# A change to a kernel

A Trainium2 kernel in raw Bass. Each change is traced through the code before it is run; then its result is given, and at the end why.

## The inputs

The reference program's inputs, by name, type and shape:

~~~text
x: float32 [16, 256, 512]
ctx_1024: float32 [16, 256, 512]
g_xattn: float32 [1]
g_ffn: float32 [1]
L0_xattn_igate_w: float32 [8, 1536]
L0_xattn_igate_b: float32 [8]
L0_xattn_fgate_w: float32 [8, 1536]
L0_xattn_fgate_b: float32 [8]
L0_xattn_ln_scale: float32 [512]
L0_ffn_router_w: float32 [16, 512]
L0_ffn_expert_gate: float32 [16, 512, 256]
L0_ffn_expert_up: float32 [16, 512, 256]
L0_ffn_expert_down: float32 [16, 256, 512]
L0_ffn_shared_gate: float32 [512, 512]
L0_ffn_shared_up: float32 [512, 512]
L0_ffn_shared_down: float32 [512, 512]
~~~

## The kernel

This version passes the check below. Parts that the changes do not touch are left out, as marked.

~~~python
from contextlib import ExitStack
import concourse.bass as bass
from concourse import mybir
F32 = mybir.dt.float32
BF16 = mybir.dt.bfloat16
I32 = mybir.dt.int32
U32 = mybir.dt.uint32
ALU = mybir.AluOpType
ACT = mybir.ActivationFunctionType
AX_X = mybir.AxisListType.X
P = 128
B, S, D = 16, 256, 512
NH, DH = 8, 64
E, I = 16, 256
IS = 512
FG = 32
TOPK = 2
T = B * S
ST = S // P
NT = T // P
DC = D // P
IC = I // P
SC = IS // P
LN_EPS = 1e-5
NORM_EPS = 1e-6
QK_SCALE = DH ** -0.5
MASK = 1e30
CAP = T + P
DUMP = E * CAP
TILES = (T * TOPK + E * (P - 1)) // P
TILES += TILES % 2
RING = 4
XRING = 4
TRI = S + P
VW = DH + 1
class Event:
    def __init__(self, sem, per=1, start=0):
        self.sem, self.per, self.start = sem, per, start
    def upto(self, n, k=None):
        value = n * self.per + (self.per if k is None else k)
        if isinstance(value, int) and value <= 0:
            return 0
        return value + self.start
class Item:
    def __init__(self, i, offset):
        self.i, self.offset = i, offset
        self.n = i * 2 + offset
        self.half = i + offset // 2
        self.par = offset % 2
    def __add__(self, k):
        return Item(self.i, self.offset + k)
def flamingo_kernel(nc, x, ctx_in, g_xattn, g_ffn, igate_w, igate_b, fgate_w, fgate_b, ln_scale,
# ... lines 53 to 57 left out
    routed_x = nc.dram_tensor("routed_x", (DUMP + P, D), F32).ap()
    routed_y = nc.dram_tensor("routed_y", (TILES * P, D), F32).ap()
    with ExitStack() as stack:
        def sb(name, shape, dt=F32):
            return stack.enter_context(nc.sbuf_tensor(name, shape, dt))
        def event(name, per=1, start=0):
            return Event(stack.enter_context(nc.semaphore(name)), per, start)
        bank = [stack.enter_context(nc.psum_tensor(f"bank{n}", [P, 512], F32)) for n in range(8)]
        TP, SM, MB, QK, HO, FF = bank[0], bank[1], bank[2:4], bank[4:6], bank[6], bank[7]
# ... lines 67 to 84 left out
        EW = DC * 2 * I + IC * D
# ... lines 86 to 150 left out
        sh_actT = sb("sh_actT", [P, SC, S])
        base_out = sb("base_out", [P, NT, D])
        all_hot = sb("all_hot", [P, B, ST * TOPK, E], BF16)
        all_slot = sb("all_slot", [P, B, ST * TOPK])
# ... lines 155 to 181 left out
        weights_in = event("weights_in", 16)
        pool_const = event("pool_const")
        stood = event("stood")
        act_const = event("act_const")
# ... lines 186 to 268 left out
        N_SMALL = 8
        N_SHARED = 3
        def apart(eng):
            eng.sem_inc(stood.sem, 1)
        block = stack.enter_context(nc.Block())
        @block.sync
        def _(sp):
            def load_x(b):
                sp.dma_start(base_out[:, bass.ds(b.n * ST, ST), :],
                             x_tok[bass.ds(b.n, 1)].rearrange("a p j d -> (a p) j d")).then_inc(x_in[b.par].sem, 16)
            def load_ctx(b):
                sp.dma_start(cs_in[:, b.par, :, :], c_tok[bass.ds(b.n, 1)].rearrange("a p j d -> (a p) j d")
                             ).then_inc(c_in[b.par].sem, 16)
            for n in range(2):
                load_x(Item(0, n))
                load_ctx(Item(0, n))
            with sp.Fori(0, (B - 2) // 2) as i:
                for u in range(2):
                    b = Item(i, 2 + u)
                    sp.wait_ge(ctxT_made.sem, ctxT_made.upto(b.n - 2))
                    apart(sp)
                    sp.wait_ge(v_made.sem, v_made.upto(b.n - 2))
                    apart(sp)
                    load_ctx(b)
                    sp.wait_ge(x_in[b.par].sem, x_in[b.par].upto(b.half - 1))
                    apart(sp)
                    load_x(b)
            def load_tile(n, k):
                row = sp.value_load(row_tab[0:1, bass.ds(n, 1)], min_val=0, max_val=DUMP)
                sp.dma_start(xt[:, k, :], routed_x[bass.ds(row, P), :]).then_inc(xt_in[k].sem, 16)
            sp.wait_ge(tables_made.sem, tables_made.upto(0))
            for par in range(2):
                sp.wait_ge(scattered[par].sem, scattered[par].upto(B // 2 - 1))
            sp.wait_ge(padded.sem, padded.upto(E))
            for n in range(XRING - 1):
                load_tile(n, n)
            def store_tile(t, par):
                sp.wait_ge(y_copied.sem, y_copied.upto(t))
                apart(sp)
                sp.dma_start(routed_y[bass.ds(t * P, P), :], y_out[:, par, :]).then_inc(y_stored[par].sem, 16)
            def turn(n, k, ahead=True):
                if ahead:
                    sp.wait_ge(xt_turned.sem, xt_turned.upto(n - 1))
                    apart(sp)
                    load_tile(n + XRING - 1, (k + XRING - 1) % XRING)
                store_tile(n, k % 2)
            turn(0, 0)
            turn(1, 1)
            turn(2, 2)
            turn(3, 3)
            with sp.Fori(0, (TILES - 2 * XRING) // XRING) as i:
                for k in range(XRING):
                    turn(i * XRING + XRING + k, k)
            for n in range(TILES - XRING, TILES):
                turn(n, n % XRING, n + XRING - 1 < TILES)
            with sp.Fori(0, NT // 4) as i:
                for k in range(4):
                    n = i * 4 + k
                    sp.wait_ge(fin_made.sem, fin_made.upto(n))
                    sp.dma_start(out_tok[bass.ds(n * P, P), :], fin[:, k, :]).then_inc(out_stored[k].sem, 16)
            for k in range(4):
                sp.wait_ge(out_stored[k].sem, out_stored[k].upto(NT // 4 - 1))
        @block.gpsimd
        def _(pool):
            g = nc.gpsimd
            made = [0]
            def const(ins):
                made[0] += 1
                ins.then_inc(pool_const.sem, 1)
            def settle():
                pool.wait_ge(pool_const.sem, made[0])
            def select(ap, fill, op, base, p_step, pattern):
                settle()
                const(g.affine_select(out=ap, in_=ap, compare_op=op, fill=fill, base=base,
                                      pattern=pattern, channel_multiplier=p_step))
            const(g.memset(ident[:], 0.0))
            const(g.memset(identb[:], 0.0))
            const(g.memset(one[:], 1.0))
            const(g.memset(gate_wT[:], 0.0))
            const(g.memset(key_max[:], 0.0))
            const(g.memset(before_b[:], 1.0))
            const(g.memset(ones_b[:], 1.0))
            const(g.memset(mask_b[:], 0.0))
            const(g.memset(head_sel[:], 0.0))
            const(g.memset(v_aug[:], 1.0))
            const(g.memset(taken[:], 0.0))
            const(g.memset(minus_half[:], -0.5))
            const(g.memset(max_parts[:], 0.0))
            select(ident[:], 1.0, ALU.not_equal, 0, 1, [[-1, P]])
            select(identb[:], 1.0, ALU.not_equal, 0, 1, [[-1, P]])
            select(before_b[:], 0.0, ALU.is_gt, 0, -1, [[1, P]])
            select(mask_b[:], MASK, ALU.is_ge, 0, -1, [[1, P]])
            for part in range(3):
                select(head_sel[:], 1.0, ALU.not_equal, -32 * part, 1, [[-1, NH], [0, P]])
            const(g.iota(expert_no[:], pattern=[[1, E]], base=0, channel_multiplier=0,
                         allow_small_or_imprecise_dtypes=True))
            const(g.iota(expert_row[:], pattern=[[CAP, E]], base=0, channel_multiplier=0,
                         allow_small_or_imprecise_dtypes=True))
            const(g.iota(part_no[:], pattern=[[0, 1]], base=0, channel_multiplier=1,
                         allow_small_or_imprecise_dtypes=True))
            assert made[0] == POOL_CONSTS
            settle()
            def load_expert(e, k):
                sides = (
                    (w_gu[:, k, :, 0:I], expert_gate, DC), (w_gu[:, k, :, I:2 * I], expert_up, DC),
                    (w_dn[:, k, :, :], expert_down, IC),
                )
                for to, of, c in sides:
                    src = of[bass.ds(e, 1)].rearrange("a (c p) i -> (a p) c i", p=P)
                    pool.dma_start(to, src).then_inc(expert_dma.sem, 16)
            for e in range(RING - 2):
                load_expert(e, e)
            def values(b):
                pool.wait_ge(c_in[b.par].sem, c_in[b.par].upto(b.half))
                pool.wait_ge(pv_made.sem, pv_made.upto(b.n - 2))
                apart(pool)
                g.tensor_copy(v_aug[:, b.par, :, :, 0:DH],
                              cs_in[:, b.par, :, :].rearrange("p j (h d) -> p j h d", h=NH)
                              ).then_inc(v_made.sem, 1)
            def scatter(b):
                pool.wait_ge(slots_made.sem, slots_made.upto(b.n))
                apart(pool)
                for j in range(ST):
                    for k in range(TOPK):
                        c = j * TOPK + k
                        pool.indirect_dma_start(
                            out=routed_x, in_=x2n[:, b.par, j, :], in_offset=None,
                            out_offset=bass.IndirectOffsetOnAxis(ap=slot_u[:, b.par, c:c + 1], axis=0),
                        ).then_inc(scattered[b.par].sem, 16)
            def rstd(b, made, var, to, told):
                pool.wait_ge(made.sem, made.upto(b.n))
                g.tensor_tensor(to[:, :], var[:, :], minus_half[:, :], ALU.pow).then_inc(told.sem, 1)
            def stats(b):
                rstd(b, ln_var_made, ln_var, ln_rstd, ln_rstd_made)
            def h_stats(b):
                rstd(b, h_var_made, h_var, h_rstd, h_rstd_made)
            def x2_stats(b):
                rstd(b, x2_var_made, x2_var, x2_rstd, x2_rstd_made)
            def step(t, front=True, attend=True, route=True, rest=True):
                F, A, G, H = t + 1, t, t + -1, t + -2
                if front:
                    stats(F)
                    values(F)
                if route:
                    x2_stats(G)
                if rest:
                    scatter(H)
                if attend:
                    h_stats(A)
            step(Item(0, -1), attend=False, route=False, rest=False)
            step(Item(0, 0), route=False, rest=False)
            step(Item(0, 1), rest=False)
            step(Item(0, 2))
            with pool.Fori(0, (B - 4) // 2) as i:
                step(Item(i, 3))
                step(Item(i, 4))
            step(Item(0, B - 1), front=False)
            step(Item(0, B), front=False, attend=False)
            step(Item(0, B + 1), front=False, attend=False, route=False)
            pool.wait_ge(pads_made.sem, pads_made.upto(0))
            for e in range(E):
                pool.indirect_dma_start(
                    out=routed_x, in_=zeros[:, :], in_offset=None,
                    out_offset=bass.IndirectOffsetOnAxis(ap=pad_u[:, e:e + 1], axis=0),
                ).then_inc(padded.sem, 16)
            pool.dma_start(routed_x[DUMP:DUMP + P, :], zeros[:, :]).then_inc(padded.sem, 16)
            pool.wait_ge(sh_down_made.sem, sh_down_made.upto(B - 1))
            for e in range(RING - 2, RING):
                load_expert(e, e)
            pool.wait_ge(expert_dma.sem, expert_dma.upto(RING - 1))
            pool.sem_inc(expert_in.sem, RING)
            pool.wait_ge(tables_made.sem, tables_made.upto(0))
            with pool.Fori(0, (E - RING) // RING) as i:
                for k in range(RING):
                    e = i * RING + RING + k
                    used = pool.value_load(first_tab[0:1, bass.ds(e - (RING - 1), 1)],
                                           min_val=0, max_val=TILES)
                    pool.wait_ge(y_made.sem, used + y_made.start)
                    load_expert(e, k)
                    pool.wait_ge(expert_dma.sem, expert_dma.upto(e))
                    pool.sem_inc(expert_in.sem, 1)
            for par in range(2):
                pool.wait_ge(y_stored[par].sem, y_stored[par].upto(TILES // 2 - 1))
            def gather(n, k):
                pool.wait_ge(y_at_made.sem, y_at_made.upto(n))
                apart(pool)
                for c in range(TOPK):
                    pool.indirect_dma_start(
                        out=y_in[:, k, c, :], in_=routed_y, out_offset=None,
                        in_offset=bass.IndirectOffsetOnAxis(ap=y_at[:, k, c:c + 1], axis=0),
                    ).then_inc(y_got[k].sem, 16)
# ... lines 460 to 466 left out
        def _(act):
# ... lines 468 to 484 left out
            def turn_out(j, to):
                return s.copy(to[:, :, j * P:(j + 1) * P], TP[:, :].rearrange("p (c t) -> p c t", c=DC))
            def turn_ctx(b, j):
                act.wait_ge(ctx_turned.sem, ctx_turned.upto(b.n, j + 1))
                act.wait_ge(qk_made.sem, qk_made.upto(b.n - 2))
                turn_out(j, ctxT[:, b.par]).then_inc(ctxT_made.sem, 1)
            def turn_x(b, j):
                act.wait_ge(xn_turned.sem, xn_turned.upto(b.n, j + 1))
                turn_out(j, xnT[:, b.par]).then_inc(xnT_made.sem, 1)
            def turn(b, j):
                act.wait_ge(x2_turned.sem, x2_turned.upto(b.n, j + 1))
                act.wait_ge(sh_made.sem, sh_made.upto(b.n - 1))
                turn_out(j, x2nT[:]).then_inc(x2nT_made.sem, 1)
            def log_gates(b):
                act.wait_ge(f_abs_made.sem, f_abs_made.upto(b.n))
                s.activation(f_row[FG:, :], f_row[FG:, :], ACT.Exp, scale=-1.0).then_inc(f_exp_made.sem, 1)
                act.wait_ge(f_exp_made.sem, f_exp_made.upto(b.n))
                s.activation(f_row[FG:, :], f_row[FG:, :], ACT.Ln, bias=1.0).then_inc(f_ln_made.sem, 1)
            def columns(b):
                act.wait_ge(key_made.sem, key_made.upto(b.n))
                act.wait_ge(heads_made.sem, heads_made.upto(b.n - 2))
                s.activation(norm_floor[:, b.par], max_log[:, :, :], ACT.Exp, scale=-1.0
                             ).then_inc(floor_made.sem, 1)
            def head(b, h):
                act.wait_ge(key_made.sem, key_made.upto(b.n))
                act.wait_ge(max_spread.sem, max_spread.upto(b.n, h + 1))
                act.wait_ge(c_made.sem, c_made.upto(b.n, h - 1))
                k = h % 2
                s.activation(decay[:, k, 0:S], MB[k][:, 0:S], ACT.Exp,
                             bias=key_log[:, b.par, 0, h:h + 1], scale=-1.0)
                s.activation(decay[:, k, S:TRI], MB[k][:, S:TRI], ACT.Exp,
                             bias=key_log[:, b.par, 1, h:h + 1], scale=-1.0).then_inc(decay_made.sem, 1)
            def top(b):
                act.wait_ge(gap_made.sem, gap_made.upto(b.n))
                s.activation(gap_exp[:, :], gap[:, :], ACT.Exp).then_inc(gap_exp_made.sem, 1)
            def shared(b, m):
                act.wait_ge(sh_made.sem, sh_made.upto(b.n, m + 1))
                act.wait_ge(sh_silu_made.sem, sh_silu_made.upto(b.n, m))
                s.activation(silu_t[:, :], FF[:, 0:S], ACT.Tanh, scale=0.5).then_inc(sh_tanh_made.sem, 1)
            def step(t, front=True, attend=True, route=True, rest=True):
                F, A, G, H = t + 1, t, t + -1, t + -2
# ... lines 526 to 532 left out
                    turn_ctx(F, 0)
                if rest:
                    shared(H, 3)
                if attend:
                    head(A, 2)
                if front:
                    turn_ctx(F, 1)
                if attend:
                    head(A, 3)
                if front:
                    turn_x(F, 0)
                if attend:
                    head(A, 4)
                if front:
                    turn_x(F, 1)
                if rest:
                    top(H)
                if attend:
                    head(A, 5)
                if route:
                    turn(G, 0)
                if attend:
                    head(A, 6)
                if route:
                    turn(G, 1)
                if front:
                    log_gates(F)
                if route:
                    shared(G, 0)
                if attend:
                    head(A, 7)
                if route:
                    shared(G, 1)
                if front:
                    columns(F)
            step(Item(0, -1), attend=False, route=False, rest=False)
            step(Item(0, 0), route=False, rest=False)
            step(Item(0, 1), rest=False)
            step(Item(0, 2))
            with act.Fori(0, (B - 4) // 2) as i:
                step(Item(i, 3))
                step(Item(i, 4))
            step(Item(0, B - 1), front=False)
            step(Item(0, B), front=False, attend=False)
            step(Item(0, B + 1), front=False, attend=False, route=False)
            def copy_x(t):
                act.wait_ge(xt_turned.sem, xt_turned.upto(t.n))
                s.copy(xtT[:, t.par, :], bank[t.par][:, :]).then_inc(xtT_made.sem, 1)
            def tanh_gate(t):
                act.wait_ge(gu_made.sem, gu_made.upto(t.n))
                s.activation(act_t[:, t.par, :], bank[2 + t.par][:, 0:I], ACT.Tanh, scale=0.5
                             ).then_inc(act_tanh_made.sem, 1)
            def copy_y(t):
                act.wait_ge(y_made.sem, y_made.upto(t.n))
                act.wait_ge(y_stored[t.par].sem, y_stored[t.par].upto(t.half - 1))
                s.copy(y_out[:, t.par, :], bank[5 + t.par][:, :]).then_inc(y_copied.sem, 1)
            def expert_step(t, ahead2=True, ahead1=True):
                if ahead2:
                    copy_x(t + 2)
                if ahead1:
                    tanh_gate(t + 1)
                copy_y(t)
            copy_x(Item(0, 0))
            copy_x(Item(0, 1))
            tanh_gate(Item(0, 0))
            expert_step(Item(0, 0))
            expert_step(Item(0, 1))
            with act.Fori(0, (TILES - 4) // 2) as i:
                expert_step(Item(i, 2))
                expert_step(Item(i, 3))
            expert_step(Item(0, TILES - 2), ahead2=False)
            expert_step(Item(0, TILES - 1), ahead2=False, ahead1=False)
        @block.tensor
        def _(pe):
            mm, tr = nc.tensor.matmul, nc.tensor.transpose
            pe.wait_ge(pool_const.sem, POOL_CONSTS)
            pe.wait_ge(small_in.sem, small_in.upto(N_SMALL - 1))
            for c in range(3 * DC):
                tr(SM[:, c * 16:(c + 1) * 16], gate_rows[:, c * P:(c + 1) * P], ident[0:2 * NH, 0:2 * NH])
            for c in range(DC):
                last = tr(SM[:, (3 * DC + c) * 16:(3 * DC + c + 1) * 16],
                          router_rows[:, c * P:(c + 1) * P], ident[0:E, 0:E])
            last.then_inc(wT_made.sem, 1)
            pe.wait_ge(wT_copied.sem, 5)
            def turn_tile(src):
                for c in range(DC):
                    last = tr(TP[:, c * P:(c + 1) * P], src[:, c * P:(c + 1) * P], ident[:, :])
                return last
            def turn(b, j, front):
                pe.wait_ge(x2n_made.sem, x2n_made.upto(b.n, j + 1))
                pe.wait_ge(x2nT_made.sem, x2nT_made.upto(b.n, j))
                if front:
                    pe.wait_ge(xnT_made.sem, xnT_made.upto(b.n + 2))
                else:
                    pe.wait_ge(xnT_made.sem, xnT_made.upto(B - 1))
                turn_tile(x2n[:, b.par, j, :]).then_inc(x2_turned.sem, 1)
            def turn_ctx(b, j):
                pe.wait_ge(c_in[b.par].sem, c_in[b.par].upto(b.half))
                pe.wait_ge(ctxT_made.sem, ctxT_made.upto(b.n, j))
                pe.wait_ge(xnT_made.sem, xnT_made.upto(b.n - 1))
                pe.wait_ge(x2nT_made.sem, x2nT_made.upto(b.n - 3))
                turn_tile(cs_in[:, b.par, j, :]).then_inc(ctx_turned.sem, 1)
            def turn_x(b, j):
                pe.wait_ge(xn_made.sem, xn_made.upto(b.n, j + 1))
                pe.wait_ge(ctxT_made.sem, ctxT_made.upto(b.n))
                pe.wait_ge(xnT_made.sem, xnT_made.upto(b.n, j))
                turn_tile(xn[:, j, :]).then_inc(xn_turned.sem, 1)
            def gates_pe(b):
                pe.wait_ge(xnT_made.sem, xnT_made.upto(b.n))
                pe.wait_ge(ctxT_made.sem, ctxT_made.upto(b.n))
                pe.wait_ge(key_made.sem, key_made.upto(b.n - 1))
                for c in range(2 * DC):
                    src = (xnT if c < DC else ctxT)[:, b.par, c % DC, :]
                    last = mm(SM[0:FG + NH, 0:S], gate_wT[:, c, :], src, start=(c == 0), stop=(c == 2 * DC - 1))
                last.then_inc(gates_made.sem, 1)
            def columns(b, route):
                pe.wait_ge(row_step.sem, row_step.upto(b.n, 5))
                if route:
                    pe.wait_ge(logits_made.sem, logits_made.upto(b.n - 2))
                else:
                    pe.wait_ge(gates_read.sem, gates_read.upto(b.n))
                apart(pe)
                for j in range(ST):
                    last = tr(row_columns[:, j, :], key_max[:, j * P:(j + 1) * P], ident[0:FG + NH, 0:FG + NH])
                last.then_inc(columns_turned.sem, 1)
            def head(b, h):
                k = h % 2
                rows = slice(DH * (h % 2), DH * (h % 2) + DH)
                c = h // 2
                pe.wait_ge(xnT_made.sem, xnT_made.upto(b.n))
                pe.wait_ge(ctxT_made.sem, ctxT_made.upto(b.n))
                pe.wait_ge(row_step.sem, row_step.upto(b.n))
                pe.wait_ge(c_made.sem, c_made.upto(b.n, h - 1))
                pe.wait_ge(decay_made.sem, decay_made.upto(b.n, h - 1))
                mm(QK[k][:, 0:S], ctxT[rows, b.par, c, 0:P], xnT[rows, b.par, c, 0:S],
                   start=True, stop=True)
                mm(QK[k][:, S:TRI], ctxT[rows, b.par, c, P:S], xnT[rows, b.par, c, P:S],
                   start=True, stop=True).then_inc(qk_made.sem, 1)
                for at, n in ((0, S), (S, P)):
                    mm(MB[k][:, at:at + n], head_sel[0:96, h, :], max_parts[0:96, b.par, S - n:S],
                       start=True, stop=False)
                    last = mm(MB[k][:, at:at + P], identb[:, :], mask_b[:, :], start=False, stop=True)
                last.then_inc(max_spread.sem, 1)
            def pv(b, h):
                k = h % 2
                pe.wait_ge(c_made.sem, c_made.upto(b.n, h + 1))
                pe.wait_ge(v_made.sem, v_made.upto(b.n))
                if h % 2 == 0:
                    pe.wait_ge(heads_made.sem, heads_made.upto(b.n, h // 2))
                r = 2 * k * VW
                mm(HO[:, r:r + VW], cmat[:, k, 0:P], v_aug[:, b.par, 0, h, :], start=True, stop=True)
                mm(HO[:, r + VW:r + 2 * VW], cmat[:, k, P:S], v_aug[:, b.par, 0, h, :],
                   start=True, stop=False)
                mm(HO[:, r + VW:r + 2 * VW], cmat[:, k, S:TRI], v_aug[:, b.par, 1, h, :],
                   start=False, stop=True).then_inc(pv_made.sem, 1)
            def rank(b, front, attend):
                pe.wait_ge(chosen_made.sem, chosen_made.upto(b.n, 2))
                if front:
                    pe.wait_ge(gates_read.sem, gates_read.upto(b.n + 3))
                elif attend:
                    pe.wait_ge(key_made.sem, key_made.upto(b.n + 2))
                mm(SM[:, 0:E], before_b[:, :], chosen[:, 0, :], start=True, stop=False)
                mm(SM[:, 0:E], ones_b[:, :], taken[:, b.par, :], start=False, stop=True)
                mm(SM[:, E:2 * E], before_b[:, :], chosen[:, 1, :], start=True, stop=False)
                mm(SM[:, E:2 * E], ones_b[:, :], taken_mid[:, :], start=False, stop=True
                   ).then_inc(ranks_made.sem, 1)
# ... lines 699 to 719 left out
            def shared_down(b, j):
                pe.wait_ge(sh_act_made.sem, sh_act_made.upto(b.n))
                if j:
                    pe.wait_ge(base_made.sem, base_made.upto(b.n, j))
                for m in range(SC):
                    last = mm(FF[:, :], sh_actT[:, m, j * P:(j + 1) * P], sh_down[:, m, :],
                              start=(m == 0), stop=(m == SC - 1))
                last.then_inc(sh_down_made.sem, 1)
            def step(t, front=True, attend=True, route=True, rest=True):
                F, A, G, H = t + 1, t, t + -1, t + -2
# ... lines 730 to 799 left out
            pe.wait_ge(table_step.sem, TABLE_STEPS)
            tr(SM[0:1, 0:P], tile_info[:, 2:3], ident[:, :])
            tr(SM[0:1, P:2 * P], tile_info[:, 3:4], ident[:, :]).then_inc(tables_turned.sem, 1)
            def turn_rows(n, t, k):
                pe.wait_ge(xt_in[k].sem, n)
                pe.wait_ge(xtT_made.sem, xtT_made.upto(t.n - 2))
                for c in range(DC):
                    last = tr(bank[t.par][:, c * P:(c + 1) * P], xt[:, k, c * P:(c + 1) * P], ident[:, :])
                last.then_inc(xt_turned.sem, 1)
            def expert_of(t):
                return pe.value_load(expert_tab[0:1, bass.ds(t.n, 1)], min_val=0, max_val=E - 1)
            def gate_up(t):
                e = expert_of(t)
                slot = pe.snap(e % RING)
                pe.wait_ge(expert_in.sem, e + 1)
                pe.wait_ge(xtT_made.sem, xtT_made.upto(t.n))
                pe.wait_ge(act_made.sem, act_made.upto(t.n - 2))
                for c in range(DC):
                    last = mm(bank[2 + t.par][:, :], xtT[:, t.par, c * P:(c + 1) * P],
                              w_gu[:, bass.ds(slot, 1), c, :].rearrange("p a i -> p (a i)"),
                              start=(c == 0), stop=(c == DC - 1))
                last.then_inc(gu_made.sem, 1)
            def turn_act(t):
                pe.wait_ge(act_made.sem, act_made.upto(t.n))
                pe.wait_ge(actT_made.sem, actT_made.upto(t.n - 1))
                for c in range(IC):
                    last = tr(bank[4][:, c * P:(c + 1) * P], act_a[:, t.par, c * P:(c + 1) * P], ident[:, :])
                last.then_inc(act_turned.sem, 1)
            def down(t):
                slot = pe.snap(expert_of(t) % RING)
                pe.wait_ge(actT_made.sem, actT_made.upto(t.n))
                pe.wait_ge(y_copied.sem, y_copied.upto(t.n - 2))
                for c in range(IC):
                    last = mm(bank[5 + t.par][:, :], act_aT[:, t.par, c * P:(c + 1) * P],
                              w_dn[:, bass.ds(slot, 1), c, :].rearrange("p a i -> p (a i)"),
                              start=(c == 0), stop=(c == IC - 1))
                last.then_inc(y_made.sem, 1)
            def expert_step(t, k, lap, ahead2=True, ahead1=True):
                if ahead2:
                    turn_rows(lap * 16 + 16, t + 2, k)
                turn_act(t)
                if ahead1:
                    gate_up(t + 1)
                down(t)
            pe.sem_inc(y_made.sem, y_made.start)
            pe.wait_ge(expert_in.sem, RING)
            pe.wait_ge(tables_made.sem, tables_made.upto(0))
            turn_rows(16, Item(0, 0), 0)
            turn_rows(16, Item(0, 1), 1)
            gate_up(Item(0, 0))
            expert_step(Item(0, 0), 2, 0)
            expert_step(Item(0, 1), 3, 0)
            with pe.Fori(0, (TILES - 4) // 4) as i:
                for u in range(4):
                    expert_step(Item(i * 2, 2 + u), u, i + 1)
            for n in range(TILES - 2, TILES):
                expert_step(Item(0, n), 0, 0, ahead2=False, ahead1=n + 1 < TILES)
        @block.vector
        def _(dve):
            v = nc.vector
            pe_w = SM[:, 0:(3 * DC + DC) * 16].rearrange("p (c n) -> p c n", n=16)
            dve.wait_ge(wT_made.sem, 1)
            for k in range(2):
                v.tensor_copy(gate_wT[:, :, k * FG:k * FG + NH], pe_w[:, 0:2 * DC, k * NH:(k + 1) * NH]
                              ).then_inc(wT_copied.sem, 1)
            v.tensor_copy(router_wT[:, :, :], pe_w[:, 3 * DC:4 * DC, :]).then_inc(wT_copied.sem, 1)
            dve.wait_ge(wT_copied.sem, 3)
            for k in range(2):
                both = gate_wT[:, DC:2 * DC, k * FG:k * FG + NH]
                v.tensor_tensor(both, pe_w[:, 2 * DC:3 * DC, k * NH:(k + 1) * NH], both, ALU.add
                                ).then_inc(wT_copied.sem, 1)
            dve.wait_ge(act_const.sem, 1)
            v.tensor_scalar(ln_row[:, :], ln_row[:, :], tanh_g[:, 0:1], None, ALU.mult
                            ).then_inc(wT_copied.sem, 1)
            dve.wait_ge(wT_copied.sem, 6)
            dve.wait_ge(pool_const.sem, POOL_CONSTS)
            def base_tile(b, j):
                return base_out[:, bass.ds(b.n * ST + j, 1), :].rearrange("p a d -> p (a d)")
            def stats(b):
                dve.wait_ge(x_in[b.par].sem, x_in[b.par].upto(b.half))
                apart(dve)
                for j in range(ST):
                    v.bn_stats(ln_stat[:, j, :], base_tile(b, j)).then_inc(ln_step.sem, 1)
                for j in range(ST):
                    dve.wait_ge(ln_step.sem, ln_step.upto(b.n, j + 1))
                    apart(dve)
                    v.bn_aggr(ln_mv[:, j, :], ln_stat[:, j, :]).then_inc(ln_step.sem, 1)
                dve.wait_ge(ln_step.sem, ln_step.upto(b.n))
                v.tensor_scalar(ln_var[:, :], ln_mv[:, :, 1], LN_EPS, None, ALU.add
                                ).then_inc(ln_var_made.sem, 1)
            def norm_front(b):
                dve.wait_ge(ln_rstd_made.sem, ln_rstd_made.upto(b.n))
                dve.wait_ge(xn_turned.sem, xn_turned.upto(b.n - 1))
                for j in range(ST):
                    v.tensor_scalar(xn[:, j, :], base_tile(b, j), ln_mv[:, j, 0:1], ln_rstd[:, j:j + 1],
                                    ALU.subtract, ALU.mult).then_inc(xn_made.sem, 1)
            def gates_dve(b):
                dve.wait_ge(gates_made.sem, gates_made.upto(b.n))
                for k in range(2):
                    rows = slice(k * FG, k * FG + NH)
                    v.tensor_scalar(gates[rows, :], SM[rows, 0:S], gate_bias[rows, :], None, ALU.add
                                    ).then_inc(gates_read.sem, 1)
                dve.wait_ge(gates_read.sem, gates_read.upto(b.n))
                v.scalar_tensor_tensor(f_row[FG:, :], gates[FG:, :], -1.0, gates[FG:, :], ALU.mult, ALU.max
                                       ).then_inc(f_abs_made.sem, 1)
            def rows(b):
                dve.wait_ge(f_ln_made.sem, f_ln_made.upto(b.n))
                v.scalar_tensor_tensor(f_row[FG:, :], gates[FG:, :], 0.0, f_row[FG:, :],
                                       ALU.min, ALU.subtract).then_inc(row_step.sem, 1)
                dve.wait_ge(row_step.sem, row_step.upto(b.n, 1))
                v.tensor_tensor_scan(cum_row[:, :], one[FG:FG + NH, :].to_broadcast([NH, S]), f_row[FG:, :],
                                     0.0, ALU.mult, ALU.add).then_inc(row_step.sem, 1)
                dve.wait_ge(row_step.sem, row_step.upto(b.n, 2))
                v.tensor_tensor(key_max[0:NH, :], gates[0:NH, :], cum_row[:, :], ALU.subtract
                                ).then_inc(row_step.sem, 1)
                dve.wait_ge(row_step.sem, row_step.upto(b.n, 3))
                v.tensor_tensor_scan(max_row[:, :], key_max[0:NH, :], key_max[0:NH, :], -3.0e38,
                                     ALU.max, ALU.max).then_inc(row_step.sem, 1)
                dve.wait_ge(row_step.sem, row_step.upto(b.n, 4))
                v.tensor_tensor(key_max[FG:, :], max_row[:, :], cum_row[:, :], ALU.add
                                ).then_inc(row_step.sem, 1)
                dve.wait_ge(max_spread.sem, max_spread.upto(b.n - 2))
                v.tensor_copy(max_parts[0:NH, b.par, :], max_row[:, :]).then_inc(row_step.sem, 1)
                dve.wait_ge(row_step.sem, row_step.upto(b.n, 6))
                v.tensor_tensor(max_rest[:, :], max_row[:, :], max_parts[0:NH, b.par, :], ALU.subtract
                                ).then_inc(row_step.sem, 1)
                dve.wait_ge(row_step.sem, row_step.upto(b.n, 7))
                v.tensor_copy(max_mid[:, :], max_rest[:, :]).then_inc(row_step.sem, 1)
                dve.wait_ge(row_step.sem, row_step.upto(b.n, 8))
                v.tensor_copy(max_parts[32:32 + NH, b.par, :], max_mid[:, :]).then_inc(row_step.sem, 1)
                v.tensor_tensor(max_parts[64:64 + NH, b.par, :], max_rest[:, :], max_mid[:, :],
                                ALU.subtract).then_inc(row_step.sem, 1)
            def columns(b):
                dve.wait_ge(columns_turned.sem, columns_turned.upto(b.n))
                dve.wait_ge(decay_made.sem, decay_made.upto(b.n - 2))
                v.tensor_copy(key_log[:, b.par], row_columns[:, :, 0:NH]).then_inc(key_made.sem, 1)
                v.tensor_copy(max_log[:, :, :], row_columns[:, :, FG:]).then_inc(key_made.sem, 1)
            def head(b, h):
                k = h % 2
                dve.wait_ge(qk_made.sem, qk_made.upto(b.n, h + 1))
                dve.wait_ge(decay_made.sem, decay_made.upto(b.n, h + 1))
                dve.wait_ge(pv_made.sem, pv_made.upto(b.n, h - 1))
                v.scalar_tensor_tensor(cmat[:, k, :], QK[k][:, 0:TRI], QK_SCALE, decay[:, k, :],
                                       ALU.mult, ALU.mult).then_inc(c_made.sem, 1)
            def out_pair(b, q):
                dve.wait_ge(pv_made.sem, pv_made.upto(b.n, 2 * q + 2))
                dve.wait_ge(floor_made.sem, floor_made.upto(b.n))
                pair = HO[:, 0:2 * ST * VW].rearrange("p (h j w) -> p h j w", h=2, w=VW)
                v.scalar_tensor_tensor(norm[:, :, :], pair[:, :, :, DH], -1.0,
                                       norm_floor[:, b.par, :, 2 * q:2 * q + 2].rearrange("p j h -> p h j"),
                                       ALU.mult, ALU.max).then_inc(norm_step.sem, 1)
                dve.wait_ge(norm_step.sem, norm_step.upto(b.n, 4 * q + 1))
                v.tensor_tensor(norm_abs[:, :, :], pair[:, :, :, DH], norm[:, :, :], ALU.max
                                ).then_inc(norm_step.sem, 1)
                dve.wait_ge(norm_step.sem, norm_step.upto(b.n, 4 * q + 2))
                v.tensor_scalar(norm_e[:, :, :], norm_abs[:, :, :], NORM_EPS, None, ALU.add
                                ).then_inc(norm_step.sem, 1)
                dve.wait_ge(norm_step.sem, norm_step.upto(b.n, 4 * q + 3))
                v.reciprocal(norm_inv[:, :, :], norm_e[:, :, :]).then_inc(norm_step.sem, 1)
                dve.wait_ge(norm_step.sem, norm_step.upto(b.n, 4 * q + 4))
                v.tensor_tensor(
                    heads[:, :, 2 * q * DH:(2 * q + 2) * DH].rearrange("p j (h d) -> p h j d", h=2),
                    pair[:, :, :, 0:DH], norm_inv[:, :, :].unsqueeze(3).to_broadcast([P, 2, ST, DH]),
                    ALU.mult).then_inc(heads_made.sem, 1)
            def h_stats(b):
                dve.wait_ge(heads_made.sem, heads_made.upto(b.n))
                apart(dve)
                for j in range(ST):
                    v.bn_stats(h_stat[:, j, :], heads[:, j, :]).then_inc(post_step.sem, 1)
                for j in range(ST):
                    dve.wait_ge(post_step.sem, post_step.upto(b.n, j + 1))
                    apart(dve)
                    v.bn_aggr(h_mv[:, j, :], h_stat[:, j, :]).then_inc(post_step.sem, 1)
                dve.wait_ge(post_step.sem, post_step.upto(b.n, 2 * ST))
                v.tensor_scalar(h_var[:, :], h_mv[:, :, 1], LN_EPS, None, ALU.add).then_inc(h_var_made.sem, 1)
            def center(b):
                for j in range(ST):
                    v.scalar_tensor_tensor(heads[:, j, :], heads[:, j, :], h_mv[:, j, 0:1], ln_row[:, :],
                                           ALU.subtract, ALU.mult).then_inc(post_step.sem, 1)
            def x2_add(b):
                dve.wait_ge(post_step.sem, post_step.upto(b.n, 3 * ST))
                dve.wait_ge(h_rstd_made.sem, h_rstd_made.upto(b.n))
                for j in range(ST):
                    v.scalar_tensor_tensor(base_tile(b, j), heads[:, j, :], h_rstd[:, j:j + 1],
                                           base_tile(b, j), ALU.mult, ALU.add
                                           ).then_inc(x2_made.sem, 1)
            def x2_stats(b):
                for j in range(ST):
                    dve.wait_ge(x2_made.sem, x2_made.upto(b.n, j + 1))
                    apart(dve)
                    v.bn_stats(x2_stat[:, j, :], base_tile(b, j)).then_inc(post_step.sem, 1)
                for j in range(ST):
                    dve.wait_ge(post_step.sem, post_step.upto(b.n, 3 * ST + j + 1))
                    apart(dve)
                    v.bn_aggr(x2_mv[:, j, :], x2_stat[:, j, :]).then_inc(post_step.sem, 1)
                dve.wait_ge(post_step.sem, post_step.upto(b.n))
                v.tensor_scalar(x2_var[:, :], x2_mv[:, :, 1], LN_EPS, None, ALU.add
                                ).then_inc(x2_var_made.sem, 1)
            def post_norm(b):
                dve.wait_ge(x2_rstd_made.sem, x2_rstd_made.upto(b.n))
                dve.wait_ge(scattered[b.par].sem, scattered[b.par].upto(b.half - 1))
                for j in range(ST):
                    v.tensor_scalar(x2n[:, b.par, j, :], base_tile(b, j), x2_mv[:, j, 0:1],
                                    x2_rstd[:, j:j + 1], ALU.subtract, ALU.mult).then_inc(x2n_made.sem, 1)
            def router(b):
                dve.wait_ge(router_made.sem, router_made.upto(b.n))
                v.tensor_copy(logits[:, :, :], SM[:, 0:ST * E].rearrange("p (j n) -> p j n", j=ST)
                              ).then_inc(logits_made.sem, 1)
            def top(b):
                dve.wait_ge(logits_made.sem, logits_made.upto(b.n))
                apart(dve)
                for j in range(ST):
# ... lines 1012 to 1014 left out
                    v.max_index(top8_at[:, j, :], top8[:, j, :], logits[:, j, :]).then_inc(top_step.sem, 1)
                v.tensor_tensor(gap[:, :], top8[:, :, 1], top8[:, :, 0], ALU.subtract
                                ).then_inc(gap_made.sem, 1)
                dve.wait_ge(top_step.sem, top_step.upto(b.n, 2 * ST))
                v.tensor_copy(top_at[:, :, :], top8_at[:, :, 0:TOPK]).then_inc(top_step.sem, 1)
                dve.wait_ge(top_step.sem, top_step.upto(b.n, 2 * ST + 1))
                for j in range(ST):
                    for k in range(TOPK):
                        v.tensor_scalar(one_hot[:, j, k, :], expert_no[:, :], top_at[:, j, k:k + 1], None,
                                        ALU.is_equal).then_inc(hot_made.sem, 1)
                dve.wait_ge(hot_made.sem, hot_made.upto(b.n))
# ... lines 1026 to 1034 left out
                dve.wait_ge(gap_exp_made.sem, gap_exp_made.upto(b.n))
                v.tensor_scalar(gap_den[:, :], gap_exp[:, :], 1.0, None, ALU.add).then_inc(w_step.sem, 1)
                dve.wait_ge(w_step.sem, w_step.upto(b.n, 1))
                v.reciprocal(top_w[:, :, 0], gap_den[:, :]).then_inc(w_step.sem, 1)
                dve.wait_ge(w_step.sem, w_step.upto(b.n, 2))
                v.tensor_tensor(top_w[:, :, 1], top_w[:, :, 0], gap_exp[:, :], ALU.mult
                                ).then_inc(w_step.sem, 1)
                dve.wait_ge(w_step.sem, w_step.upto(b.n, 3))
                v.tensor_scalar(all_w[:, bass.ds(b.n, 1), :].rearrange("p a n -> p (a n)"),
                                top_w[:, :, :].rearrange("p j k -> p (j k)"), tanh_g[:, 1:2], None,
                                ALU.mult).then_inc(route_kept.sem, 1)
                v.tensor_copy(all_hot[:, bass.ds(b.n, 1)].rearrange("p a n e -> p (a n e)"),
                              one_hot[:, :, :, :].rearrange("p j k e -> p (j k e)")
                              ).then_inc(route_kept.sem, 1)
            def rank(b):
# ... lines 1050 to 1054 left out
                v.tensor_tensor(place_pick[:, :, :].rearrange("p (j k) e -> p j k e", j=ST), one_hot[:, :, :, :],
                                place[:, :, :].unsqueeze(2).to_broadcast([P, ST, TOPK, E]), ALU.mult
                                ).then_inc(place_step.sem, 1)
                dve.wait_ge(place_step.sem, place_step.upto(b.n, 2))
# ... lines 1059 to 1064 left out
            def shared(b, m):
                dve.wait_ge(sh_tanh_made.sem, sh_tanh_made.upto(b.n, m + 1))
                dve.wait_ge(sh_act_made.sem, sh_act_made.upto(b.n, m))
                v.scalar_tensor_tensor(silu_g[:, :], silu_t[:, :], 1.0, FF[:, 0:S], ALU.add, ALU.mult
                                       ).then_inc(sh_silu_made.sem, 1)
                dve.wait_ge(sh_silu_made.sem, sh_silu_made.upto(b.n, m + 1))
                dve.wait_ge(sh_down_made.sem, sh_down_made.upto(b.n - 1))
                v.scalar_tensor_tensor(sh_actT[:, m, :], silu_g[:, :], 0.5, FF[:, S:2 * S], ALU.mult, ALU.mult
                                ).then_inc(sh_act_made.sem, 1)
            def shared_down(b, j):
                dve.wait_ge(sh_down_made.sem, sh_down_made.upto(b.n, j + 1))
                v.scalar_tensor_tensor(base_tile(b, j), FF[:, :], tanh_g[:, 1:2], base_tile(b, j),
                                       ALU.mult, ALU.add
                                       ).then_inc(base_made.sem, 1)
            def step(t, front=True, attend=True, route=True, rest=True):
                F, A, G, H = t + 1, t, t + -1, t + -2
# ... lines 1081 to 1148 left out
            def then(ins):
                steps[0] += 1
                ins.then_inc(table_step.sem, 1)
                dve.wait_ge(table_step.sem, steps[0])
# ... lines 1153 to 1155 left out
            then(v.tensor_tensor(pad_f[:, :], count[:, :], expert_row[:, :], ALU.add))
            then(v.tensor_scalar(pad_f[:, :], pad_f[:, :], part_no[:, 0:1], None, ALU.add))
            v.tensor_copy(pad_u[:, :], pad_f[:, :]).then_inc(pads_made.sem, 1)
            then(v.tensor_scalar(count_i[:, :], count[:, :], float(P - 1), None, ALU.add))
            then(v.tensor_scalar(tiles_i[:, :], count_i[:, :], P.bit_length() - 1, None,
                                 ALU.arith_shift_right))
            then(v.tensor_copy(tiles_f[:, :], tiles_i[:, :]))
            then(v.tensor_tensor_scan(tile_end[:, :], tiles_f[:, :], zeros[:, 0:E], 0.0, ALU.add, ALU.add))
            then(v.tensor_tensor(tile_first[:, :], tile_end[:, :], tiles_f[:, :], ALU.subtract))
            then(v.tensor_scalar(ended[:, :], tile_end[:, :], part_no[:, 0:1], None, ALU.is_le))
            then(v.tensor_reduce(tile_info[:, 0:1], ended[:, :], AX_X, ALU.add))
            then(v.tensor_tensor(ended_at[:, :], ended[:, :], tile_end[:, :], ALU.mult))
            then(v.tensor_reduce(tile_info[:, 1:2], ended_at[:, :], AX_X, ALU.max))
            then(v.tensor_tensor(tile_info[:, 1:2], part_no[:, 0:1], tile_info[:, 1:2], ALU.subtract))
            then(v.tensor_scalar(tile_info[:, 1:2], tile_info[:, 1:2], float(P), None, ALU.mult))
            then(v.tensor_scalar(tile_info[:, 2:3], tile_info[:, 0:1], float(CAP), tile_info[:, 1:2],
                                 ALU.mult, ALU.add))
            then(v.tensor_scalar(tile_info[:, 2:3], tile_info[:, 2:3], float(DUMP), None, ALU.min))
            then(v.tensor_scalar(tile_info[:, 3:4], tile_info[:, 0:1], float(E - 1), None, ALU.min))
            assert steps[0] == TABLE_STEPS
            v.tensor_copy(first_tab[:, :], tile_first[0:1, :])
# ... lines 1177 to 1179 left out
            def silu(t):
                dve.wait_ge(act_tanh_made.sem, act_tanh_made.upto(t.n))
                v.scalar_tensor_tensor(act_g[:, t.par, :], act_t[:, t.par, :], 1.0,
                                       bank[2 + t.par][:, 0:I], ALU.add, ALU.mult
                                       ).then_inc(act_silu_made.sem, 1)
                dve.wait_ge(act_silu_made.sem, act_silu_made.upto(t.n))
                v.scalar_tensor_tensor(act_a[:, t.par, :], act_g[:, t.par, :], 0.5,
                                       bank[2 + t.par][:, I:2 * I], ALU.mult, ALU.mult
                                       ).then_inc(act_made.sem, 1)
            def copy_actT(t):
                dve.wait_ge(act_turned.sem, act_turned.upto(t.n))
                dve.wait_ge(y_made.sem, y_made.upto(t.n - 2))
                v.tensor_copy(act_aT[:, t.par, :], bank[4][:, 0:I]).then_inc(actT_made.sem, 1)
            def expert_step(t, ahead1=True):
                copy_actT(t)
                if ahead1:
                    silu(t + 1)
            silu(Item(0, 0))
            expert_step(Item(0, 0))
            expert_step(Item(0, 1))
            then(v.tensor_scalar(shift[:, :], tile_first[:, :], float(P), None, ALU.mult))
            then(v.tensor_tensor(shift[:, :], shift[:, :], expert_row[:, :], ALU.subtract))
            hot = all_hot[:, :, :, :].rearrange("p b n e -> p (b n) e")
            then(v.tensor_tensor(hot_shift, hot, shift[:, :].unsqueeze(1).to_broadcast([P, B * ST * TOPK, E]),
                                 ALU.mult))
            then(v.tensor_reduce(y_slot_f[:, :], hot_shift, AX_X, ALU.add))
            then(v.tensor_tensor(y_slot_f[:, :], y_slot_f[:, :],
# ... lines 1207 to 1213 left out
            def place_rows(n, k):
                v.tensor_copy(y_at[:, k, :], y_slot[:, bass.ds(n * TOPK, TOPK)]).then_inc(y_at_made.sem, 1)
            weights = all_w[:, :, :].rearrange("p b n -> p (b n)")
            def combine(lap, k, more=True):
                n = lap * 4 + k
                dve.wait_ge(y_got[k].sem, y_got[k].upto(lap))
                v.scalar_tensor_tensor(y_in[:, k, 0, :], y_in[:, k, 0, :], weights[:, bass.ds(n * TOPK, 1)],
                                       base_out[:, bass.ds(n, 1), :].rearrange("p a d -> p (a d)"),
                                       ALU.mult, ALU.add).then_inc(fin_step.sem, 1)
                dve.wait_ge(fin_step.sem, fin_step.upto(n))
                dve.wait_ge(out_stored[k].sem, out_stored[k].upto(lap - 1))
                v.scalar_tensor_tensor(fin[:, k, :], y_in[:, k, 1, :], weights[:, bass.ds(n * TOPK + 1, 1)],
                                       y_in[:, k, 0, :], ALU.mult, ALU.add).then_inc(fin_made.sem, 1)
                if more:
                    place_rows(n + 4, k)
# ... lines 1229 to 1238 left out
POOL_CONSTS = 23
TABLE_STEPS = 18
_INS = ['x', 'ctx_1024', 'g_xattn', 'g_ffn', 'L0_xattn_igate_w', 'L0_xattn_igate_b', 'L0_xattn_fgate_w',
        'L0_xattn_fgate_b', 'L0_xattn_ln_scale', 'L0_ffn_router_w', 'L0_ffn_expert_gate', 'L0_ffn_expert_up',
        'L0_ffn_expert_down', 'L0_ffn_shared_gate', 'L0_ffn_shared_up', 'L0_ffn_shared_down']
_OUTS = [((B, S, D), 'float32')]
def kernel(**inputs):
# ... lines 1246 to 1251 left out
    for name in _INS:
        a = _np.ascontiguousarray(inputs[name])
        arrays[f"in_{name}_dram"] = a
        args.append(nc.dram_tensor(f"in_{name}_dram", a.shape, _mybir.dt.from_np(a.dtype), kind="ExternalInput").ap())
    for i, (shape, dtype) in enumerate(_OUTS):
        dt = _mybir.dt.from_np(_np.dtype(dtype))
        args.append(nc.dram_tensor(f"out_{i}_dram", shape, dt, kind="ExternalOutput").ap())
# ... lines 1259 to 1263 left out
~~~

## The check

Each version is built for the chip and then run in the instruction-level simulator with its race detector on. The run must end, and the outputs must be finite and agree with the reference within bounds. A version can fail by a data race, a semaphore race, a deadlock, NaN or inf, wrong values, a read of memory that it has not written, or a refusal by the build. The simulator fills memory that was never written with NaN and refuses most reads of bytes that still belong to an earlier tile. The race detector takes semaphore waits and drains, with what follows from them, as order. Queue order serves between TensorE's matmuls and transposes, except in the row-tile case below; on another engine it does not order a compute instruction's write after an earlier compute instruction's read, whatever the distance. It also counts as data races, when nothing orders them, two engines on one PSUM bank and 32-partition quadrant, reads included; two matmuls from different row tiles of one tiling mode into one bank and quadrant; and two Pool instructions in which different Q7 cores both read or both write the same 16 partitions, the cores being counted from each operand's start partition. A wait on an engine's compute instruction covers its earlier compute instructions. Most reads of SBUF or PSUM bytes last written under another tensor's name are refused, padding included.

## Change 1, to the kernel above

~~~diff
--- before.py
+++ after.py
@@ -376,6 +376,18 @@
                 for to, of, c in sides:
                     src = of[bass.ds(e, 1)].rearrange("a (c p) i -> (a p) c i", p=P)
                     pool.dma_start(to, src).then_inc(expert_dma.sem, 16)
+            tA = base_out[:, 20:26, :].rearrange("p a d -> p (a d)")
+            tC = base_out[:, 26:32, :].rearrange("p a d -> p (a d)")
+            const(g.memset(tA, 1.0))
+            settle()
+            const(g.tensor_copy(tC[:, :], tA[:, :]))
+            settle()
+            const(g.tensor_tensor(tC[:, :], tA[:, :], tC[:, :], ALU.subtract))
+            settle()
+            const(g.tensor_copy(tC[:, 0:1536], tA[:, 0:1536]))
+            settle()
+            const(g.tensor_scalar(tC[:, 0:1536], tA[:, 0:1536], 1.0, None, ALU.mult))
+            settle()
             for e in range(RING - 2):
                 load_expert(e, e)
             def values(b):
@@ -605,7 +617,7 @@
         @block.tensor
         def _(pe):
             mm, tr = nc.tensor.matmul, nc.tensor.transpose
-            pe.wait_ge(pool_const.sem, POOL_CONSTS)
+            pe.wait_ge(pool_const.sem, POOL_CONSTS + 5)
             pe.wait_ge(small_in.sem, small_in.upto(N_SMALL - 1))
             for c in range(3 * DC):
                 tr(SM[:, c * 16:(c + 1) * 16], gate_rows[:, c * P:(c + 1) * P], ident[0:2 * NH, 0:2 * NH])
@@ -872,7 +884,7 @@
             v.tensor_scalar(ln_row[:, :], ln_row[:, :], tanh_g[:, 0:1], None, ALU.mult
                             ).then_inc(wT_copied.sem, 1)
             dve.wait_ge(wT_copied.sem, 6)
-            dve.wait_ge(pool_const.sem, POOL_CONSTS)
+            dve.wait_ge(pool_const.sem, POOL_CONSTS + 5)
             def base_tile(b, j):
                 return base_out[:, bass.ds(b.n * ST + j, 1), :].rearrange("p a d -> p (a d)")
             def stats(b):
~~~

### Trace

1. The diff by hunk.
 - Hunk 1, Pool block, after `load_expert` is defined and before its first call: two views of `base_out`, `tA` (rows 20 to 25) and `tC` (rows 26 to 31), and five Pool instructions wrapped in `const(...)`, each followed by `settle()`. Semaphore touched: `pool_const`.
 - Hunk 2, TensorE block: the opening wait goes from `POOL_CONSTS` to `POOL_CONSTS + 5`.
 - Hunk 3, VectorE block: the wait before `base_tile` changes the same way.

2. Shapes and bounds. `base_out = sb("base_out", [P, NT, D])` has T = 16 * 256 = 4096, NT = 32 and D = 512. Rows 20:26 and 26:32 lie inside 32 and do not overlap. Six rows of 512 are adjacent along the partition, so `"p a d -> p (a d)"` gives [128, 3072] at unit step. `tC[:, 0:1536]` is the first half of that. Every operand starts at partition 0 and takes its partitions from dim 0. No tensor is added, so SBUF does not grow.

3. Operand legality. All five instructions are fp32 from SBUF to SBUF on GpSimd, with no PSUM operand. The Trainium skill lists memset and `tensor_copy` among GpSimd's operations and measures `tensor_tensor` there. The printed kernel already runs `g.tensor_tensor(..., ALU.pow)` in `rstd`. The remaining form is `tensor_scalar` with an immediate 1.0 and ALU.mult, an elementwise operation with one input. Whether Pool takes that form is not stated in so many words; nothing about its operands (one fp32 SBUF tensor, one fp32 immediate, one fp32 SBUF output of equal shape) conflicts with a printed rule. A small doubt stays open here.

4. Counting `pool_const`. Thirteen memsets, four selects before the loop, three `head_sel` selects and three iotas make 23, which agrees with `POOL_CONSTS = 23`. Does the assert `made[0] == POOL_CONSTS` now break? It stands before `settle()` and before the definition of `load_expert`, so it is evaluated at 23. The new instructions raise `made[0]` to 24, 25, 26, 27 and 28, and no later printed line tests it. The value 23 + 5 = 28 is exactly what TensorE and VectorE wait for, so both waits are reachable and only the last increment meets them.

5. Could one of the new `settle()` waits be met by different increments? Before the first new instruction the semaphore has been waited to 23. The memset raises it to 24 and the wait is for 24; the copy makes 25 and the wait is for 25; likewise up to 28. One increment is outstanding at each wait, all from Pool. A wait elsewhere for 23 in the unseen ScalarE lines would be met by the 23rd increment, which Pool waits for before issuing the 24th, so the extra increments cannot stand in for an earlier one. Whether such a wait exists is left out.

6. Pool to Pool order. Is each read behind its producer?
 - The memset writes `tA`; `settle()` at 24; the copy reads `tA` and writes `tC`; `settle()` at 25.
 - `tensor_tensor` reads `tA` and `tC` and writes `tC`, element on itself; `settle()` at 26.
 - The copy writes the front half of `tC` after its reader has finished; `settle()` at 27.
 - `tensor_scalar` reads and writes the same front half, element on itself; `settle()` at 28.
 The skill warns that consecutive Pool instructions are no barrier between Q7 cores and asks for a wait on the producer's semaphore. Those waits are present, and since all operands start at partition 0, each core stays on its own 16 partitions anyway.

7. First reads. `tA` is written under the name `base_out` before it is read. `tC` is fully written by the first copy before `tensor_tensor` reads it. No NaN enters: `tA` is 1.0, `tC` becomes 1.0, then 0.0, then its front half 1.0 again.

8. Against the x loads, the main suspicion: `base_out` is also the destination of `load_x`, on SP, which runs beside Pool from the start. `load_x(Item(0, 0))` and `load_x(Item(0, 1))` write rows 0 to 3 without any wait. Those miss rows 20 to 31.
 In the loop, trips i = 0 to 6 load b = 2 to 15, rows 2b and 2b + 1. Rows 20 to 31 belong to b = 10 to 15, thus i = 4, 5 and 6.
 - First trip, b = 2: the wait is `v_made.upto(0)` = 1, rows 4 and 5, outside the scratch.
 - Middle trip, b = 10: `v_made.upto(8)` = 9, rows 20 and 21.
 - Last, b = 15: `v_made.upto(13)` = 14, rows 30 and 31.
 `v_made` is raised only in the printed `values`, by a Pool `tensor_copy` issued after the scratch work, and Pool had passed `settle()` at 28 before any of those. SP's wait on `v_made` therefore places every scratch access before these loads. Write after write and write after read are both ordered.

9. Do wrong values survive? Every row from 20 to 31 is replaced by a load before use: `stats(b)` on VectorE opens with `x_in[b.par].upto(b.half)`. For b = 10 that is half 5, the sixth even load, value 96 from a zero start. Consecutive loads of one parity are separated by SP's `x_in[b.par].upto(b.half - 1)`, so the count cannot be filled by a later load. The 1.0 and 0.0 contents reach neither `x2_add` nor `combine`.

10. Other users of rows 20 to 31 early on. The printed `base_tile` uses go through b.n, and `stats(0)` comes after VectorE's wait for 28. Whether left-out setup lines borrow `base_out` is unseen and not guessed at.

11. Deadlock. The new Pool block waits only on Pool's own increments. TensorE and VectorE start later, and Pool's first `load_expert` starts later, but no printed line before 28 on Pool needs TensorE or VectorE. SP's first loads wait for nothing. The cycle would need Pool to wait on an engine held at 28, and it does not. A VectorE two-port operation can block Pool's SBUF port only for its own duration, by the skill's account.

12. Weighing. The riskiest new access is the scratch write into rows 20 to 31, which SP overwrites later; `sp.wait_ge(v_made.sem, v_made.upto(b.n - 2))` before `load_x(b)` closes it, with `settle()` on the Pool side. What remains is the build's view of Pool `tensor_scalar` and the unseen setup lines. The added instructions compute nothing the kernel uses, but outputs stay as before. The forecast is a pass.

Verdict before the run: it passes the check (chance of passing: 90 in 100).

### Result

The version passed the check.

## Why change 1 passed

A near version failed with a data race:

~~~text
RaceCondition: Single-core race (core 0)
READ(base_out) without proper synchronization with prior op WRITE(base_out) which is Pool instruction #29, but this READ is only synchronized with Pool instructions through #28.
Prior Instruction I-510 :  PL Memset wait:S[pool_const]>=23 out=[dt.float32@base_out_set+10240:[[16384, 128], [1, 3072]]] mode=Const constant=1065353216 
Current Instruction I-512 :  PL TensorCopy wait:S[pool_const]>=23 out=[dt.float32@base_out_set+13312:[[16384, 128], [1, 3072]]] in=[dt.float32@base_out_set+10240:[[16384, 128], [1, 3072]]] 
~~~

From that version to this one:

~~~diff
--- before.py
+++ after.py
@@ -379,13 +379,13 @@
             tA = base_out[:, 20:26, :].rearrange("p a d -> p (a d)")
             tC = base_out[:, 26:32, :].rearrange("p a d -> p (a d)")
-            g.memset(tA, 1.0)
+            const(g.memset(tA, 1.0))
             settle()
-            g.tensor_copy(tC[:, :], tA[:, :])
+            const(g.tensor_copy(tC[:, :], tA[:, :]))
             settle()
-            g.tensor_tensor(tC[:, :], tA[:, :], tC[:, :], ALU.subtract)
+            const(g.tensor_tensor(tC[:, :], tA[:, :], tC[:, :], ALU.subtract))
             settle()
-            g.tensor_copy(tC[:, 0:1536], tA[:, 0:1536])
+            const(g.tensor_copy(tC[:, 0:1536], tA[:, 0:1536]))
             settle()
-            g.tensor_scalar(tC[:, 0:1536], tA[:, 0:1536], 1.0, None, ALU.mult)
+            const(g.tensor_scalar(tC[:, 0:1536], tA[:, 0:1536], 1.0, None, ALU.mult))
             settle()
             for e in range(RING - 2):
@@ -618,5 +618,5 @@
         def _(pe):
             mm, tr = nc.tensor.matmul, nc.tensor.transpose
-            pe.wait_ge(pool_const.sem, POOL_CONSTS)
+            pe.wait_ge(pool_const.sem, POOL_CONSTS + 5)
             pe.wait_ge(small_in.sem, small_in.upto(N_SMALL - 1))
             for c in range(3 * DC):
@@ -885,5 +885,5 @@
                             ).then_inc(wT_copied.sem, 1)
             dve.wait_ge(wT_copied.sem, 6)
-            dve.wait_ge(pool_const.sem, POOL_CONSTS)
+            dve.wait_ge(pool_const.sem, POOL_CONSTS + 5)
             def base_tile(b, j):
                 return base_out[:, bass.ds(b.n * ST + j, 1), :].rearrange("p a d -> p (a d)")
~~~

The place most easily broken is the chain of five Pool instructions through `tA` and `tC`: each after the first reads or rewrites bytes that the instruction before it wrote. `settle()` waits for `made[0]`, and only `const(...)` raises `made[0]` and attaches `then_inc(pool_const.sem, 1)`. Because each new instruction is wrapped, the waits are for 24, 25, 26, 27 and 28, each on the completion of the instruction just before.

In the near version the bare `g.memset(tA, 1.0)` raised nothing, so `settle()` still waited for 23. The message shows it: I-512 TensorCopy carries `S[pool_const]>=23`, and is synchronized only through Pool instruction #28, while the memset I-510 is #29. The wait was already met and covered nothing new.

The rule is from a skill page and the message together: consecutive Pool instructions are not ordered by program order as data requires; a wait that covers the producer's completion, or an explicit drain, is needed.

SP's later loads into rows 20 to 31 are kept behind by `sp.wait_ge(v_made.sem, v_made.upto(b.n - 2))`, since `values` on Pool follows the last `settle()`.

On a chip. No chip run of this version is shown, and a pass in the simulator leaves that open.

The trace in hindsight. The forecast was right. Step 6 decided it, with the counts of steps 4 and 5. One statement in step 6 is false: `tensor_scalar` does not read the half that it writes, since it reads `tA[:, 0:1536]` and writes `tC[:, 0:1536]`; its order is still right, because `settle()` at 27 puts it after the copy whose bytes it rewrites, and `tA` was last written by the memset. Step 6 adds that "each core stays on its own 16 partitions anyway"; that is true of the operands here, yet the near version's message shows the check still demands the wait. The pass settles step 3's open doubt for this build: Pool took the `tensor_scalar` with an immediate. It also settles, for the check, the left-out setup lines of step 10 and the possible ScalarE wait of step 5; neither was guessed at.

To carry over. Where instructions are added after the last counted increment and before a counted wait on the Pool engine, check that each one, or a later Pool compute instruction before the wait, increments the semaphore and raises the count that the wait uses; a wait whose target did not move orders none of them.
